# A change to a kernel

A Trainium2 kernel in raw Bass. Each change is traced through the code before it is run; then its result is given, and at the end why.

## The inputs

From the reference program:

~~~python
kernel_name = 'mk_audio_tower_d1_tok_audfeat512_r4_d1e34b'
~~~

The reference program's inputs, by name, type and shape:

~~~text
x: float32 [32, 256, 23]
L0_tok_W: float32 [128, 115]
L0_tok_b: float32 [128]
L0_tok_gamma: float32 [128]
L0_tok_beta: float32 [128]
L0_attn_W_dq: float32 [128, 64]
L0_attn_W_uq: float32 [64, 128]
L0_attn_W_qr: float32 [64, 16]
L0_attn_W_dkv: float32 [128, 85]
L0_attn_W_ukv: float32 [85, 256]
L0_attn_W_kr: float32 [128, 16]
L0_attn_W_o: float32 [128, 128]
L0_attn_q_ln_g: float32 [64]
L0_attn_q_ln_b: float32 [64]
L0_attn_kv_ln_g: float32 [85]
L0_attn_kv_ln_b: float32 [85]
L0_ffn_gw1: float32 [128, 64]
L0_ffn_gb1: float32 [64]
L0_ffn_gw2: float32 [64, 8]
L0_ffn_gb2: float32 [8]
L0_ffn_we1: float32 [8, 128, 256]
L0_ffn_be1: float32 [8, 256]
L0_ffn_we2: float32 [8, 256, 128]
L0_ffn_be2: float32 [8, 128]
~~~

## The kernel

This version passes the check below. Parts that the changes do not touch are left out, as marked.

~~~python
from contextlib import ExitStack
import numpy as np
import concourse.bass as bass
from concourse import mybir
F32 = mybir.dt.float32
F32R = mybir.dt.float32r
BF16 = mybir.dt.bfloat16
ALU = mybir.AluOpType
ACT = mybir.ActivationFunctionType
AX = mybir.AxisListType
B, T_IN, D_IN = 32, 256, 23
CTX = 5
T = T_IN - (CTX - 1)
TILE = T // 2
K_IN = CTX * D_IN
D = 128
N_TOK = B * T
CH = 2 * T
N_CH = N_TOK // CH
N_TILES = N_TOK // TILE
HEADS, DH, R = 8, 16, 2
DQ = DH + R
Q_PROJ, KV_PROJ = D // 2, 2 * D // 3
ROT = HEADS * R
EXPERTS, HID = 8, 256
EPS = 1e-5
SCALE = float(1.0 / np.sqrt(np.float32(DQ)))
STACK = 3 * DQ
SLOT = 64
TW = SLOT + STACK + 2
# ... lines 31 to 36 left out
def batches(n, top):
    return min(max(n, 0), top) if isinstance(n, int) else n
def before(b, parity):
    return (b - parity) // 2
def wait(eng, sem, value):
    if not isinstance(value, int) or value > 0:
        eng.wait_ge(sem, value)
def pipeline(eng, n, lag, step):
    head = lag + 2 - lag % 2
    for s in range(head):
        step(s, s % 2, lambda k, s=s: 0 <= s - k < n)
    with eng.Fori(head, n - 1, 2) as i:
        for p in range(2):
            step(i + p, p, lambda k: True)
    for s in range(n, n + lag):
        step(s, s % 2, lambda k, s=s: 0 <= s - k < n)
def build(nc, A, out):
    ctx = ExitStack()
    with ctx:
        def sb(name, shape, dt=F32, where=ctx):
            return where.enter_context(nc.sbuf_tensor(name, shape, dt))
        def sem(name):
            return ctx.enter_context(nc.semaphore(name))
        h = sb("h", [D, N_TOK])
        eye = sb("eye", [128, 128])
# ... lines 62 to 76 left out
        with early:
            def eb(name, shape, dt=F32):
                return sb(name, shape, dt, early)
            vecs = eb("vecs", [D, 16])
            bn = eb("bn", [D, N_CH, 6])
            bn_mv = eb("bn_mv", [D, 2])
            wdq = eb("wdq", [D, Q_PROJ])
            wdkv = eb("wdkv", [D, KV_PROJ + 1])
            wq_raw = eb("wq_raw", [Q_PROJ, D + 2 * ROT])
            wk_raw = eb("wk_raw", [KV_PROJ, 2 * D])
            wkr = eb("wkr", [D, 2 * ROT])
# ... lines 88 to 94 stand in the diff
            stat_lo = eb("stat_lo", [D, STAT_W], F32R)
            proj_hi = eb("proj_hi", [D, PROJ_W], F32R)
            proj_lo = eb("proj_lo", [D, PROJ_W], F32R)
            bias_row = eb("bias_row", [TILE, 2 * D + 2 * ROT])
            trig = eb("trig_sb", [TILE, 2, 4 * ROT])
            eye_bf = eb("eye_bf", [TILE, TILE], BF16)
            mask = eb("mask_sb", [TILE, 4, TILE], BF16)
            hs_hi = [eb(f"hs_hi{i}", [D, CH], F32R) for i in range(2)]
            hs_lo = [eb(f"hs_lo{i}", [D, CH], F32R) for i in range(2)]
            squares = [eb(f"squares{i}", [TILE, 4, STAT_W]) for i in range(2)]
            sums = eb("sums", [TILE, 3, N_TILES])
            varis = eb("varis", [TILE, 3, N_TILES])
# ... lines 107 to 113 stand in the diff
                    return sb(name, shape, dt, conv_mem)
                frames = cb("frames", [K_IN, B * T_IN])
                conv_w = cb("conv_w", [K_IN, D])
                ones = cb("ones", [128, TILE])
# ... lines 118 to 123 left out
            with ExitStack() as att_mem:
                def ab(name, shape, dt=F32):
                    return sb(name, shape, dt, att_mem)
                x_tok = [ab(f"x_tok{i}", [TILE, 2, 2, HEADS, DQ]) for i in range(2)]
                rope = [ab(f"rope{i}", [TILE, 2, 2, 2, ROT]) for i in range(2)]
                stack = [ab(f"stack{i}", [128, 2, 4, T], F32R) for i in range(2)]
                neg_max = [ab(f"neg_max{i}", [TILE, 2, 2, 4]) for i in range(2)]
                neg_max_t = [ab(f"neg_max_t{i}", [HEADS, T], F32R) for i in range(2)]
                p0 = [ab(f"p0_{i}", [TILE, 2, 4, T]) for i in range(2)]
                p1 = [ab(f"p1_{i}", [TILE, 2, 4, TILE]) for i in range(2)]
                o_sb = [ab(f"o_sb{i}", [D, 2, T]) for i in range(2)]
                o_rec = [ab(f"o_rec{i}", [TILE, 16, 1]) for i in range(2)]
                o_tok = [ab(f"o_tok{i}", [TILE, 2, D]) for i in range(2)]
                o_feat = [ab(f"o_feat{i}", [D, T]) for i in range(2)]
# ... lines 138 to 155 left out
        comb = [sb(f"comb{i}", [D, 4, EXPERTS, TILE]) for i in range(2)]
        ps = ctx.enter_context(nc.psum_tensor("ps", [128, 8, 512], F32))
        def bank(k, rows, cols, at=0):
            return ps[0:rows, k, at:at + cols]
# ... lines 160 to 180 stand in the diff
                   (wo_t[:, :], A["wo_t"]), (q_gb[:, :], A["q_gb"]), (kv_gb[:, :], A["kv_gb"])]
        CONSTS = [(eye[:, :], A["eye"]), (centre[:, :], A["centre"]), (trig[:, :, :], A["trig"]),
                  (eye_bf[:, :], A["eye_bf"]), (mask[:, :, :], A["mask"]), (rank[:, :], A["rank"])]
        FFN_IN = [(be1[:, :, :], A["be1"]), (be2[:, :], A["be2"]), (gw1[:, :], A["gw1"]),
                  (gb1[:, :], A["gb1"]), (gw2[:, :], A["gw2"])]
        v_flat = v_all[:, :, :, :].rearrange("p b t d -> p (b t d)")
# ... lines 187 to 191 left out
        def _(sp):
            sp.dma_start(conv_w[:, :], A["conv_w"]).then_inc(s_conv_in, 16)
            sp.dma_start(vecs[:, 0:3], A["vecs"]).then_inc(s_conv_in, 16)
            for i in range(CTX):
                n = B * T_IN - (CTX - 1)
                sp.dma_start(frames[i * D_IN:(i + 1) * D_IN, 0:n], A["x_t"][:, i:i + n]).then_inc(s_conv_in, 16)
            for dst, src in WEIGHTS:
                sp.dma_start(dst, src).then_inc(s_weights, 16)
            for dst, src in CONSTS:
                sp.dma_start(dst, src).then_inc(s_consts, 16)
            sp.dma_start(w1_raw, A["we1"]).then_inc(s_raw, 16)
            sp.dma_start(w2_raw, A["we2"]).then_inc(s_raw, 16)
# ... lines 204 to 217 stand in the diff
            n_comb = 4 * EXPERTS * TILE
            flat = scratch.rearrange("k t e i -> (k t e i)").rearrange("(a n) -> a n", a=1)
            def load_comb(c, p):
                sp.dma_start(comb[p][:, :, :, :].rearrange("p j e i -> p (j e i)"),
                             flat[:, bass.ds(c * n_comb, n_comb)].to_broadcast([D, n_comb]))\
                  .then_inc(s_comb_in[p], 16)
            def store(c, p):
                sp.wait_ge(s_total, EXPERTS * c + EXPERTS)
                sp.dma_start(out[:, bass.ds(c * CH, CH)], total[p][:, :]).then_inc(s_out[p], 16)
# ... lines 227 to 232 left out
            for c in range(N_CH - 2, N_CH):
                store(c, c % 2)
            for p in range(2):
# ... lines 236 to 247 stand in the diff
            def step(s, p, live):
                q = 1 - p
                if live(1):
                    b = s - 1
                    pool.wait_ge(s_scaled, 2 * b + 2)
# ... lines 253 to 255 left out
                    pool.tensor_tensor(x16, x16, qk_bias, ALU.add).then_inc(s_pool, 1)
# ... lines 257 to 259 left out
                    pool.tensor_tensor(rq, rq, r_bias, ALU.add).then_inc(s_pool, 1)
                    pool.wait_ge(s_pool, 3 * b + 2)
                    ra = rope[q][:, :, :, :, :].rearrange("p t s a r -> p (t s a r)")
                    pool.tensor_tensor(ra, ra, trig[:, :, :].rearrange("p t r -> p (t r)"), ALU.mult)\
                        .then_inc(s_pool, 1)
                    pool.wait_ge(s_pool, 3 * b + 3)
# ... lines 266 to 282 stand in the diff
            def add(c, p):
                for e in range(EXPERTS):
                    pool.wait_ge(s_part, EXPERTS * c + e + 1)
                    if e == 0:
                        wait(pool, s_out[p], 16 * before(c, p))
# ... lines 288 to 290 left out
                    pool.tensor_tensor(total[p][:, :], acc, part[e % 2][:, :], ALU.add).then_inc(s_total, 1)
# ... lines 292 to 297 left out
        def _(act):
# ... lines 299 to 305 left out
            act.activation(stat_hi[:, :], bank(4, D, STAT_W), ACT.Identity).then_inc(s_fold_hi, 1)
            act.activation(proj_hi[:, :], bank(5, D, PROJ_W), ACT.Identity).then_inc(s_fold_hi, 1)
            act.wait_ge(s_bn, N_CH + 2)
            act.activation(vecs[:, 4:5], vecs[:, 3:4], ACT.Sqrt).then_inc(s_bn_sqrt, 1)
            def stats(s, p, live):
                if live(0):
                    act.wait_ge(s_normed, s + 1)
                    wait(act, s_stat, s - 1)
                    act.activation(hs_hi[p][:, :], h[:, bass.ds(s * CH, CH)], ACT.Identity).then_inc(s_hs_hi, 1)
                if live(2):
                    c = s - 2
                    act.wait_ge(s_stat, c + 1)
                    wait(act, s_sums, c - 1)
                    act.activation(squares[p][:, :, :], ps[0:TILE, 4 * p:4 * p + 4, 0:STAT_W], ACT.Square)\
                        .then_inc(s_square, 1)
# ... lines 321 to 388 stand in the diff
                    act.wait_ge(s_cen, s)
                    wait(act, s_chain2, 6 * (s - 2))
                    act.activation(sq2[q][:, :, :], bank(CEN + q, TILE, 4 * D).rearrange("p (a b) -> p a b", a=4),
# ... lines 392 to 409 left out
            def gelu(c):
                for e in range(EXPERTS):
                    n = EXPERTS * c + e
                    for half in range(2):
                        act.wait_ge(s_up, 2 * n + half + 1)
# ... lines 415 to 421 left out
        def _(dve):
# ... lines 423 to 435 left out
            dve.wait_ge(s_pool_c, 2)
# ... lines 437 to 453 left out
            link(V.tensor_copy(yk_t[:, :], bank(6, KV_PROJ, D, D)))
            dve.wait_ge(s_fold, 2)
            V.tensor_copy(v_bias[:, :], bank(7, D, 1, 300)).then_inc(s_fold_lo, 1)
# ... lines 457 to 462 stand in the diff
                    V.bn_stats(bn[:, bass.ds(i + k, 1), :].rearrange("p a b -> p (a b)"),
                               h[:, bass.ds((i + k) * CH, CH)]).then_inc(s_bn, 1)
            dve.wait_ge(s_fold_hi, 2)
            V.tensor_tensor(stat_lo[:, :], bank(4, D, STAT_W), stat_hi[:, :].bitcast(F32), ALU.subtract)\
                .then_inc(s_fold_lo, 1)
            V.tensor_tensor(proj_lo[:, :], bank(5, D, PROJ_W), proj_hi[:, :].bitcast(F32), ALU.subtract)\
                .then_inc(s_fold_lo, 1)
# ... lines 470 to 472 left out
            V.tensor_scalar(vecs[:, 3:4], bn_mv[:, 1:2], EPS, None, ALU.add).then_inc(s_bn, 1)
# ... lines 474 to 478 left out
            def stats(s, p, live):
                q = 1 - p
                if live(0):
                    hc = h[:, bass.ds(s * CH, CH)]
                    V.tensor_scalar(hc, hc, vecs[:, 8:9], vecs[:, 10:11], ALU.mult, ALU.add).then_inc(s_normed, 1)
                if live(1):
# ... lines 485 to 487 left out
                    V.tensor_tensor(hs_lo[q][:, :], h[:, bass.ds(c * CH, CH)], hs_hi[q][:, :].bitcast(F32),
                                    ALU.subtract).then_inc(s_hs_lo, 1)
                if live(2):
                    c = s - 2
                    dve.wait_ge(s_square, c + 1)
                    for k, (at, n) in enumerate(((0, D), (D, Q_PROJ), (D + Q_PROJ, KV_PROJ))):
                        last = V.tensor_reduce(sums[:, k, bass.ds(4 * c, 4)], squares[p][:, :, at:at + n],
                                               AX.X, ALU.add)
                    last.then_inc(s_sums, 1)
# ... lines 497 to 502 left out
            V.scalar_tensor_tensor(varis[:, 2, :], sums[:, 2, :], 1.0 / KV_PROJ, rwork[:, 0, :],
                                   op0=ALU.mult, op1=ALU.add).then_inc(s_root, 1)
            dve.wait_ge(s_raw, 32)
            dve.wait_ge(s_ffn_in, 16 * len(FFN_IN))
            for hi, lo, raw in ((W1_HI, W1_LO, w1_raw), (W2_HI, W2_LO, w2_raw), (gw1_hi[:, :], gw1_lo[:, :], gw1[:, :])):
                link(V.tensor_copy(hi, raw), s_wsplit)
                link(V.tensor_tensor(lo, raw, hi.bitcast(F32), ALU.subtract), s_wsplit)
            dve.wait_ge(s_root, 2)
            rsqrt_from_root(varis[:, :, :], rstd[:, :, :], sums[:, :, :], rwork[:, :, :], s_prep)
            r_all = sums
            def per_token(k, b, shape):
# ... lines 514 to 594 stand in the diff
                    wait(dve, s_cen, s - 1)
                    if not isinstance(s, int) or s < 2:
                        dve.wait_ge(s_resid, B)
                    V.tensor_copy(hn[p][:, :], h[:, bass.ds(s * CH, CH)]).then_inc(s_hn, 1)
                if live(1):
                    c = s - 1
                    dve.wait_ge(s_sq2, c + 1)
                    V.tensor_reduce(st2[q][:, 0, :], sq2[q][:, :, :], AX.X, ALU.add).then_inc(s_chain2, 1)
# ... lines 603 to 605 left out
                if live(2):
                    c = s - 2
                    dve.wait_ge(s_xh, c + 1)
                    V.tensor_tensor(xl[:, bass.ds(c * CH, CH)], bank(XT + p, D, CH),
                                    xh[:, bass.ds(c * CH, CH)].bitcast(F32), ALU.subtract).then_inc(s_xl, 1)
                if live(1):
# ... lines 612 to 614 left out
                    V.reciprocal(r, root).then_inc(s_chain2, 1)
                    dve.wait_ge(s_chain2, 6 * c + 2)
                    V.tensor_tensor(w, r, r, ALU.mult).then_inc(s_chain2, 1)
                    dve.wait_ge(s_chain2, 6 * c + 3)
                    V.tensor_tensor(w, w, v, ALU.mult).then_inc(s_chain2, 1)
# ... lines 620 to 665 left out
            def split(n, e):
                for half in range(2):
                    dve.wait_ge(s_gelu, 2 * n + half + 1)
                    if half == 0:
                        wait(dve, s_down, n - 1)
                    V.tensor_copy(act_hi[e % 2][:, half, :], act_f[e % 2][:, half, :]).then_inc(s_act_hi, 1)
                    dve.wait_ge(s_act_hi, 2 * n + half + 1)
                    V.tensor_tensor(act_lo[e % 2][:, half, :], act_f[e % 2][:, half, :],
                                    act_hi[e % 2][:, half, :].bitcast(F32), ALU.subtract).then_inc(s_split, 1)
# ... lines 675 to 697 left out
        def _(pe):
            mm = nc.tensor.matmul
# ... lines 700 to 714 left out
            mm(bank(7, D, 1, 300), wk_raw[:, D:], kv_gb[:, 1:2], start=True, stop=True).then_inc(s_fold, 1)
            pe.wait_ge(s_fold_lo, 1)
            mm(bank(6, D, 1, 300), wo_t[:, :], v_bias[:, :], start=True, stop=True).then_inc(s_fold, 1)
# ... lines 718 to 728 left out
            def three(dst, w_hi, w_lo, x_hi, x_lo, first=True, last=True):
                mm(dst, w_hi, x_hi, start=first, stop=False)
                mm(dst, w_hi, x_lo, start=False, stop=False)
                return mm(dst, w_lo, x_hi, start=False, stop=last)
            def stats(s, p, live):
                if live(1):
                    c, q = s - 1, 1 - p
# ... lines 736 to 742 stand in the diff
                                     stat_hi[:, :], stat_lo[:, :])
                    last.then_inc(s_stat, 1)
            pipeline(pe, N_CH, 2, stats)
            def score(b, u, p):
                half, k = u % 2, u // 2
                at, rows = SLOT * half, slice(SLOT * half, SLOT * half + STACK)
                wait(pe, s_max, 6 * b + u - 1)
                if k == 0:
                    dst = bank(S + half, TILE, 4 * TILE).rearrange("p (a b) -> p a b", a=4)
                    for j in range(4):
                        mm(dst[:, j], stack[p][rows, 0, j, 0:TILE], stack[p][rows, 1, j, 0:TILE],
                           start=j == 0, stop=False, skip_group_check=True)
                    mm(dst, eye_bf[:, :], mask[:, :, :], start=False, stop=True, skip_group_check=True)\
                        .then_inc(s_score, 1)
                else:
                    dst = bank(S + half, TILE, 2 * T).rearrange("p (a b) -> p a b", a=2)
                    for j in range(2):
                        m = 2 * k - 2 + j
                        mm(dst[:, j], stack[p][rows, 0, m, TILE:], stack[p][rows, 1, m, :],
                           start=j == 0, stop=False, skip_group_check=True)
                    mm(dst[:, :, TILE:], eye_bf[:, :], mask[:, 0:2, :], start=False, stop=True,
                       skip_group_check=True).then_inc(s_score, 1)
            def score_t(b, u, q):
                half, k = u % 2, u // 2
                rows = slice(SLOT * half, SLOT * half + STACK + 1)
                if u == 0:
                    pe.wait_ge(s_m_dma[q], 32 * (before(b, q) + 1))
                wait(pe, s_exp, 6 * b + u - 1)
                if k == 0:
                    dst = bank(P + half, TILE, 4 * TILE).rearrange("p (a b) -> p a b", a=4)
                    for j in range(4):
                        last = mm(dst[:, j], stack[q][rows, 1, j, TILE:], stack[q][rows, 0, j, TILE:],
                                  start=True, stop=True)
                else:
                    dst = bank(P + half, TILE, 2 * T).rearrange("p (a b) -> p a b", a=2)
                    for j in range(2):
                        m = 2 * k - 2 + j
                        last = mm(dst[:, j], stack[q][rows, 1, m, 0:TILE], stack[q][rows, 0, m, :],
                                  start=True, stop=True)
# ... lines 782 to 867 stand in the diff
                    pe.wait_ge(s_hn, s + 1)
                    wait(pe, s_xn, s - 1)
                    for j in range(4):
                        last = mm(bank(CEN + p, TILE, D, j * D), hn[p][:, j * TILE:j * TILE + TILE], centre[:, :],
                                  start=True, stop=True)
                    last.then_inc(s_cen, 1)
                if live(2):
# ... lines 875 to 877 left out
                    for j in range(4):
                        last = nc.tensor.transpose(bank(XT + p, D, TILE, j * TILE), xn[p][:, j, :],
                                                   eye[0:TILE, 0:TILE])
                    last.then_inc(s_xt, 1)
                if live(3):
# ... lines 883 to 885 left out
                    three(bank(GATE + q, 64, CH), gw1_hi[:, :], gw1_lo[:, :], xh[:, bass.ds(c * CH, CH)],
                          xl[:, bass.ds(c * CH, CH)]).then_inc(s_gate, 1)
                if live(4):
                    c = s - 4
                    pe.wait_ge(s_gh, c + 1)
                    if not isinstance(s, int) or c < 2:
                        pe.wait_ge(s_pool_c, N_POOL_C)
                    for j in range(4):
                        last = mm(ps[0:TILE, LOGIT, bass.ds(4 * EXPERTS * c + EXPERTS * j, EXPERTS)],
# ... lines 895 to 903 left out
            def down(n, e):
                wait(pe, s_part, n - 1)
                for half in range(2):
                    pe.wait_ge(s_split, 2 * n + half + 1)
                    last = three(bank(DOWN + e % 2, D, CH), w2_hi[:, e, half, :], w2_lo[:, e, half, :],
# ... lines 909 to 914 left out
            for k in range(2 * EXPERTS):
                unit(0, k, k >= 2)
                if k == 1:
                    pe.wait_ge(s_router, R_END)
                    flat = rt[2][:, :, :].rearrange("p t e -> p (t e)")
                    for j in range(4):
                        last = nc.tensor.transpose(bank(CT, 128, TILE, j * TILE), flat[:, 128 * j:128 * j + 128],
# ... lines 922 to 967 left out
~~~

## The check

Each version is built for the chip and then run in the instruction-level simulator with its race detector on. The run must end, and the outputs must be finite and agree with the reference within bounds. A version can fail by a data race, a semaphore race, a deadlock, NaN or inf, wrong values, a read of memory that it has not written, or a refusal by the build. The simulator fills memory that was never written with NaN and refuses most reads of bytes that still belong to an earlier tile.

## Change 1, to the kernel above

~~~diff
--- before.py
+++ after.py
@@ -88,7 +88,9 @@
             wo_t = eb("wo_t", [D, D])
             q_gb = eb("q_gb", [Q_PROJ, 2])
             kv_gb = eb("kv_gb", [KV_PROJ, 2])
-            cell = eb("cell", [1, 2])
+            cell = eb("cell", [TILE, 2])
+            held = eb("held", [1, 2])
+            eye_r = eb("eye_r", [TILE, TILE], F32R)
             v_bias = eb("v_bias", [D, 1])
             o_bias = eb("o_bias", [D, 1])
             stat_hi = eb("stat_hi", [D, STAT_W], F32R)
@@ -107,7 +109,7 @@
             rstd = eb("rstd", [TILE, 3, N_TILES])
             rwork = eb("rwork", [TILE, 3, N_TILES])
             v_all = eb("v_all", [128, B, 2, D])
-            slots = [eb(f"slots{i}", [TILE, 2, 2, HEADS, SLOT]) for i in range(2)]
+            slots = [eb(f"slots{i}", [TILE, 2, 2, HEADS, SLOT], F32R) for i in range(2)]
             v_ones = [eb(f"v_ones{i}", [TILE, 2, HEADS, 32]) for i in range(2)]
             with ExitStack() as conv_mem:
                 def cb(name, shape, dt=F32):
@@ -160,21 +162,22 @@
         (s_conv_in, s_consts, s_weights, s_ffn_in, s_raw, s_pool_c, s_prep, s_fold, s_fold_hi, s_fold_lo,
          s_conv, s_relu, s_bn, s_bn_sqrt, s_normed, s_hs_hi, s_hs_lo, s_stat, s_square, s_sums, s_root,
          s_rstd, s_hi, s_lo, s_proj, s_scaled, s_pool, s_rope, s_slot_hi, s_slot_lo, s_tr, s_tr_act,
-         s_tr_dve, s_score, s_max, s_mt, s_mt_out, s_m_dma0, s_m_dma1, s_st, s_exp, s_masked, s_v_ones,
+         s_tr_dve, s_score, s_max, s_mt, s_mt_out, s_m_dma0, s_m_dma1, s_st, s_exp, s_masked, s_v_ones, s_v,
          s_pv, s_o_out, s_ot, s_rec, s_o_norm, s_nt, s_nt_out, s_wo, s_resid, s_hn, s_cen, s_sq2, s_chain2,
          s_var2, s_root2, s_xn, s_xt, s_xh, s_xl, s_gate, s_gh, s_logit, s_router, s_rexp, s_ct, s_ct_out,
          s_scratch, s_comb_in0, s_comb_in1, s_up, s_gelu, s_act_hi, s_split, s_down, s_part, s_total,
-         s_out0, s_out1, s_wsplit) = (sem(n) for n in (
+         s_out0, s_out1, s_wsplit, s_cell) = (sem(n) for n in (
             "s_conv_in s_consts s_weights s_ffn_in s_raw s_pool_c s_prep s_fold s_fold_hi s_fold_lo "
             "s_conv s_relu s_bn s_bn_sqrt s_normed s_hs_hi s_hs_lo s_stat s_square s_sums s_root "
             "s_rstd s_hi s_lo s_proj s_scaled s_pool s_rope s_slot_hi s_slot_lo s_tr s_tr_act s_tr_dve "
-            "s_score s_max s_mt s_mt_out s_m_dma0 s_m_dma1 s_st s_exp s_masked s_v_ones s_pv s_o_out "
+            "s_score s_max s_mt s_mt_out s_m_dma0 s_m_dma1 s_st s_exp s_masked s_v_ones s_v s_pv s_o_out "
             "s_ot s_rec s_o_norm s_nt s_nt_out s_wo s_resid s_hn s_cen s_sq2 s_chain2 s_var2 s_root2 "
             "s_xn s_xt s_xh s_xl s_gate s_gh s_logit s_router s_rexp s_ct s_ct_out s_scratch "
             "s_comb_in0 s_comb_in1 s_up s_gelu s_act_hi s_split s_down s_part s_total s_out0 s_out1 "
-            "s_wsplit").split())
+            "s_wsplit s_cell").split())
         s_m_dma, s_comb_in, s_out = (s_m_dma0, s_m_dma1), (s_comb_in0, s_comb_in1), (s_out0, s_out1)
         Y, S, P, M0, M1 = 0, 2, 4, 6, 7
+        TR = (M0, Y)
         CEN, XT, GATE, LOGIT, CT, UP, DOWN = 0, 2, 4, 6, 7, 0, 4
         WEIGHTS = [(wdq[:, :], A["wdq"]), (wdkv[:, 0:KV_PROJ], A["wdkv"]), (wq_raw[:, 0:D], A["wuq"]),
                    (wq_raw[:, D:D + ROT], A["wqr"]), (wk_raw[:, :], A["wukv"]), (wkr[:, 0:ROT], A["wkr"]),
@@ -204,14 +207,14 @@
             for dst, src in FFN_IN:
                 sp.dma_start(dst, src).then_inc(s_ffn_in, 16)
             def move_max(s, p, live):
-                if live(2):
-                    b = s - 2
+                if live(4):
+                    b = s - 4
                     wait(sp, s_mt_out, b + 1)
                     for half in range(2):
                         row = SLOT * half + STACK
                         sp.dma_start(stack[p][row:row + 1, 0, :, :].bitcast(F32),
                                      neg_max_t[p][4 * half:4 * half + 4, :].bitcast(F32)).then_inc(s_m_dma[p], 16)
-            pipeline(sp, B, 4, move_max)
+            pipeline(sp, B, 6, move_max)
             sp.wait_ge(s_ct_out, 1)
             sp.dma_start(scratch.rearrange("k t e i -> (t e) k i"), comb_t[:, :, :]).then_inc(s_scratch, 16)
             sp.wait_ge(s_scratch, 16)
@@ -236,12 +239,17 @@
                 sp.wait_ge(s_out[p], 16 * (N_CH // 2))
         @block.gpsimd
         def _(pool):
-            pool.memset(cell[:, :], 0.0)
+            pool.memset(held[:, :], 0.0)
+            pool.memset(cell[:, 0:1], 0.0).then_inc(s_cell, 1)
+            pool.memset(cell[:, 1:2], 1.0).then_inc(s_cell, 1)
+            pool.wait_ge(s_cell, 2)
             pool.memset(ones[:, :], 1.0).then_inc(s_pool_c, 1)
             pool.memset(wdkv[:, KV_PROJ:KV_PROJ + 1], 0.0).then_inc(s_pool_c, 1)
             for p in range(2):
-                pool.memset(slots[p][:, :, 0, :, :], 0.0).then_inc(s_pool_c, 1)
-                pool.memset(slots[p][:, :, 1, :, :], 1.0).then_inc(s_pool_c, 1)
+                for side in range(2):
+                    fill = cell[:, side:side + 1].rearrange("p (a b c) -> p a b c", a=1, b=1)
+                    pool.tensor_copy(slots[p][:, :, side, :, STACK:],
+                                     fill.to_broadcast([TILE, 2, HEADS, SLOT - STACK])).then_inc(s_pool_c, 1)
                 pool.memset(v_ones[p][:, :, :, DH:], 1.0).then_inc(s_pool_c, 1)
             pool.wait_ge(s_fold_lo, 4)
             pool.wait_ge(s_consts, 16 * len(CONSTS))
@@ -266,17 +274,17 @@
                     rr = rope[q][:, :, :, :, :].rearrange("p t s a (h r) -> p (t s) a h r", r=R)
                     pool.tensor_tensor(x_tok[q][:, :, :, :, DH:].rearrange("p t s h r -> p (t s) h r"),
                                        rr[:, :, 0], rr[:, :, 1], ALU.add).then_inc(s_rope, 1)
-                if live(3):
-                    b = s - 3
-                    for i, (units, t) in enumerate(((2, p1[q][:, :, :, :]), (6, p0[q][:, :, :, 0:TILE]))):
+                if live(4):
+                    b = s - 4
+                    for i, (units, t) in enumerate(((2, p1[p][:, :, :, :]), (6, p0[p][:, :, :, 0:TILE]))):
                         wait(pool, s_masked, 2 * b + i)
                         pool.wait_ge(s_exp, 6 * b + units)
-                        pool.tensor_tensor(cell[:, 0:1], cell[:, 1:2], cell[:, 1:2], ALU.mult)
+                        pool.tensor_tensor(held[:, 0:1], held[:, 1:2], held[:, 1:2], ALU.mult)
                         v = t.rearrange("p a b q -> p (a b) q")
                         pool.affine_select(out=v, in_=v, compare_op=ALU.is_ge, fill=0.0, base=0,
                                            pattern=[[0, HEADS], [1, TILE]], channel_multiplier=-1)\
                             .then_inc(s_masked, 1)
-            pipeline(pool, B, 4, step)
+            pipeline(pool, B, 6, step)
             pool.wait_ge(s_resid, B)
             for p in range(2):
                 pool.memset(gh[p][64:65, :], 1.0).then_inc(s_pool_c, 1)
@@ -321,68 +329,64 @@
             pipeline(act, N_CH, 2, stats)
             act.wait_ge(s_root, 1)
             act.activation(rstd[:, :, :], varis[:, :, :], ACT.Sqrt).then_inc(s_root, 1)
-            def exp(b, u, q):
+            def exp(b, u, p):
                 half, k = u % 2, u // 2
                 act.wait_ge(s_st, 6 * b + u + 1)
                 if u == 0:
                     wait(act, s_pv, b - 1)
                 if k == 0:
-                    dst, src = p1[q][:, half, :, :], bank(P + half, TILE, 4 * TILE)
+                    dst, src = p1[p][:, half, :, :], bank(P + half, TILE, 4 * TILE)
                 else:
-                    dst, src = p0[q][:, half, 2 * k - 2:2 * k, :], bank(P + half, TILE, 2 * T)
+                    dst, src = p0[p][:, half, 2 * k - 2:2 * k, :], bank(P + half, TILE, 2 * T)
                 src = src.rearrange("p (a b) -> p a b", a=4 if k == 0 else 2)
                 act.activation(dst, src, ACT.Exp, scale=SCALE).then_inc(s_exp, 1)
+            def move_stack(b, side, q):
+                act.wait_ge(s_tr, 4 * b + 2 * side + 1)
+                if side == 0:
+                    wait(act, s_st, 6 * (b - 1))
+                act.activation(stack[q][0:TW, side, :, 0:TILE],
+                               bank(TR[side], TW, 4 * TILE).rearrange("p (a b) -> p a b", a=4),
+                               ACT.Identity).then_inc(s_tr_act, 1)
             def attention(s, p, live):
                 q = 1 - p
+                if live(4):
+                    b = s - 4
+                    act.wait_ge(s_mt, b + 1)
+                    wait(act, s_m_dma[p], 16 * 2 * before(b, p))
+                    act.activation(neg_max_t[p][:, :], bank(S, HEADS, T), ACT.Identity).then_inc(s_mt_out, 1)
+                if live(6):
+                    b = s - 6
+                    act.wait_ge(s_nt, b + 1)
+                    wait(act, s_wo, b - 1)
+                    act.activation(o_feat[p][:, :], bank(S + 1, D, T), ACT.Identity).then_inc(s_nt_out, 1)
+                if live(3):
+                    move_stack(s - 3, 0, q)
+                    move_stack(s - 3, 1, q)
+                if live(5):
+                    b = s - 5
+                    act.wait_ge(s_pv, b + 1)
+                    wait(act, s_ot, b - 1)
+                    act.activation(o_sb[q][:, :, :], bank(M0, D, 2 * T).rearrange("p (a b) -> p a b", a=2),
+                                   ACT.Identity).then_inc(s_o_out, 1)
                 if live(2):
                     b = s - 2
-                    for side in range(2):
-                        act.wait_ge(s_tr, 4 * b + 2 * side + 1)
-                        if side == 0:
-                            wait(act, s_st, 6 * (b - 1))
-                        act.activation(stack[p][0:TW, side, :, 0:TILE],
-                                       bank(M0, TW, 4 * TILE).rearrange("p (a b) -> p a b", a=4),
-                                       ACT.Identity).then_inc(s_tr_act, 1)
-                if live(4):
-                    b = s - 4
-                    act.wait_ge(s_pv, b + 1)
-                    wait(act, s_ot, b - 1)
-                    act.activation(o_sb[p][:, :, :], bank(M0, D, 2 * T).rearrange("p (a b) -> p a b", a=2),
-                                   ACT.Identity).then_inc(s_o_out, 1)
-                if live(3):
-                    exp(s - 3, 0, q)
-                    exp(s - 3, 1, q)
-                if live(4):
-                    b = s - 4
-                    act.wait_ge(s_nt, b + 1)
-                    wait(act, s_wo, b - 1)
-                    act.activation(o_feat[p][:, :], bank(M0, D, T), ACT.Identity).then_inc(s_nt_out, 1)
-                if live(3):
-                    exp(s - 3, 2, q)
-                if live(1):
-                    b = s - 1
                     act.wait_ge(s_rope, b + 1)
                     wait(act, s_tr, 4 * (b - 1))
-                    sl = slots[q][:, :, :, :, :].bitcast(F32R)
+                    sl = slots[p]
                     act.activation(sl[:, :, :, :, 0:DQ].rearrange("p t s h d -> p (t s h) d"),
-                                   x_tok[q][:, :, :, :, :].rearrange("p t s h d -> p (t s h) d"),
+                                   x_tok[p][:, :, :, :, :].rearrange("p t s h d -> p (t s h) d"),
                                    ACT.Identity).then_inc(s_slot_hi, 1)
                     for side in range(2):
                         at = DQ * (1 + side)
-                        act.activation(sl[:, :, side, :, at:at + DQ], x_tok[q][:, :, side, :, :],
+                        act.activation(sl[:, :, side, :, at:at + DQ], x_tok[p][:, :, side, :, :],
                                        ACT.Identity).then_inc(s_slot_hi, 1)
-                if live(3):
-                    for u in range(3, 6):
-                        exp(s - 3, u, q)
+                if live(4):
+                    for u in range(6):
+                        exp(s - 4, u, p)
                 if live(0):
                     wait(act, s_proj, s - 1)
                     act.activation(hs_hi[p][:, 0:T], h[:, bass.ds(s * T, T)], ACT.Identity).then_inc(s_hi, 1)
-                if live(2):
-                    b = s - 2
-                    act.wait_ge(s_mt, b + 1)
-                    wait(act, s_m_dma[p], 32 * before(b, p))
-                    act.activation(neg_max_t[p][:, :], bank(M0, HEADS, T), ACT.Identity).then_inc(s_mt_out, 1)
-            pipeline(act, B, 4, attention)
+            pipeline(act, B, 6, attention)
             def gate(s, p, live):
                 q = 1 - p
                 if live(1):
@@ -457,6 +461,8 @@
             V.tensor_copy(bias_row[:, :], bank(7, TILE, 2 * D + 2 * ROT)).then_inc(s_fold_lo, 1)
             dve.wait_ge(s_fold, 3)
             V.tensor_copy(o_bias[:, :], bank(6, D, 1, 300)).then_inc(s_fold_lo, 1)
+            dve.wait_ge(s_consts, 16 * len(CONSTS))
+            V.tensor_copy(eye_r[:, :], eye[0:TILE, 0:TILE]).then_inc(s_fold_lo, 1)
             with dve.Fori(0, N_CH - 3, 4) as i:
                 for k in range(4):
                     dve.wait_ge(s_relu, i + k + 1)
@@ -514,81 +520,90 @@
                 v = r_all[:, k, bass.ds(2 * b, 2)]
                 return (v.rearrange("p (t a) -> p t a", a=1) if len(shape) == 3 else
                         v.rearrange("p (t a c) -> p t a c", a=1, c=1)).to_broadcast(shape)
+            def scale(b, q):
+                dve.wait_ge(s_proj, b + 1)
+                wait(dve, s_slot_hi, 3 * (b - 1))
+                y = ps[0:TILE, Y:Y + 2, :]
+                wide = [TILE, 2, HEADS, DH]
+                for side in range(2):
+                    V.tensor_tensor(x_tok[q][:, :, side, :, 0:DH],
+                                    y[:, :, side * D:side * D + D].rearrange("p t (h d) -> p t h d", d=DH),
+                                    per_token(1 + side, b, wide), ALU.mult)
+                for side in range(2):
+                    at = 3 * D + 2 * ROT * side
+                    V.tensor_tensor(rope[q][:, :, side, :, :].rearrange("p t a r -> p t (a r)"),
+                                    y[:, :, at:at + 2 * ROT], per_token(1 - side, b, [TILE, 2, 2 * ROT]),
+                                    ALU.mult).then_inc(s_scaled, 1)
+                V.tensor_tensor(v_all[0:TILE, bass.ds(b, 1), :, :].rearrange("p b t d -> p (b t) d"),
+                                y[:, :, 2 * D:3 * D], per_token(2, b, [TILE, 2, D]), ALU.mult).then_inc(s_v, 1)
+            def neg_maximum(b, u, q):
+                half, k = u % 2, u // 2
+                dve.wait_ge(s_score, 6 * b + u + 1)
+                if u == 0:
+                    wait(dve, s_mt, b - 1)
+                if k == 0:
+                    dst, src = neg_max[q][:, 0, half, :], bank(S + half, TILE, 4 * TILE)
+                else:
+                    dst, src = neg_max[q][:, 1, half, 2 * k - 2:2 * k], bank(S + half, TILE, 2 * T)
+                src = src.rearrange("p (a b) -> p a b", a=4 if k == 0 else 2)
+                V.tensor_reduce(dst, src, AX.X, ALU.max, negate=True).then_inc(s_max, 1)
             def attention(s, p, live):
                 q = 1 - p
-                if live(2):
-                    b = s - 2
+                if live(4):
+                    b = s - 4
+                    dve.wait_ge(s_v, b + 1)
+                    wait(dve, s_pv, b - 1)
+                    V.tensor_copy(v_ones[p][:, :, :, 0:DH].rearrange("p t h d -> p (t h) d"),
+                                  v_all[0:TILE, bass.ds(b, 1), :, :].rearrange("p b t (h d) -> p (b t h) d", d=DH))\
+                        .then_inc(s_v_ones, 1)
+                if live(3):
+                    b = s - 3
                     for side in range(2):
                         dve.wait_ge(s_tr, 4 * b + 2 * side + 2)
                         if side == 0:
                             wait(dve, s_st, 6 * (b - 1))
-                        V.tensor_copy(stack[p][0:TW, side, :, TILE:],
-                                      bank(M1, TW, 4 * TILE).rearrange("p (a b) -> p a b", a=4))\
+                        V.tensor_copy(stack[q][0:TW, side, :, TILE:],
+                                      bank(TR[side] + 1, TW, 4 * TILE).rearrange("p (a b) -> p a b", a=4))\
                             .then_inc(s_tr_dve, 1)
-                if live(1):
-                    b = s - 1
-                    dve.wait_ge(s_proj, b + 1)
-                    wait(dve, s_slot_hi, 3 * (b - 1))
-                    y = ps[0:TILE, Y:Y + 2, :]
-                    wide = [TILE, 2, HEADS, DH]
-                    for side in range(2):
-                        V.tensor_tensor(x_tok[q][:, :, side, :, 0:DH],
-                                        y[:, :, side * D:side * D + D].rearrange("p t (h d) -> p t h d", d=DH),
-                                        per_token(1 + side, b, wide), ALU.mult)
-                    V.tensor_tensor(v_all[0:TILE, bass.ds(b, 1), :, :].rearrange("p b t d -> p (b t) d"),
-                                    y[:, :, 2 * D:3 * D], per_token(2, b, [TILE, 2, D]), ALU.mult)
-                    for side in range(2):
-                        at = 3 * D + 2 * ROT * side
-                        V.tensor_tensor(rope[q][:, :, side, :, :].rearrange("p t a r -> p t (a r)"),
-                                        y[:, :, at:at + 2 * ROT], per_token(1 - side, b, [TILE, 2, 2 * ROT]),
-                                        ALU.mult).then_inc(s_scaled, 1)
-                if live(4):
-                    b = s - 4
-                    dve.wait_ge(s_ot, b + 1)
-                    o = bank(M1, TILE, 512).rearrange("p (a c) -> p a c", c=32)
-                    V.reciprocal(o_rec[p][:, :, :], o[:, :, DH:DH + 1]).then_inc(s_rec, 1)
-                    dve.wait_ge(s_rec, b + 1)
-                    wait(dve, s_nt, b - 1)
-                    V.tensor_tensor(o_tok[p][:, :, :].rearrange("p t (a d) -> p (t a) d", d=DH), o[:, :, 0:DH],
-                                    o_rec[p][:, :, :].to_broadcast([TILE, 16, DH]), ALU.mult).then_inc(s_o_norm, 1)
-                if live(3):
-                    b = s - 3
-                    dve.wait_ge(s_scaled, 2 * b + 2)
-                    wait(dve, s_pv, b - 1)
-                    V.tensor_copy(v_ones[q][:, :, :, 0:DH].rearrange("p t h d -> p (t h) d"),
-                                  v_all[0:TILE, bass.ds(b, 1), :, :].rearrange("p b t (h d) -> p (b t h) d", d=DH))\
-                        .then_inc(s_v_ones, 1)
-                for u in range(6):
-                    if live(2):
-                        b, half, k = s - 2, u % 2, u // 2
-                        dve.wait_ge(s_score, 6 * b + u + 1)
-                        if u == 0:
-                            wait(dve, s_mt, b - 1)
-                        if k == 0:
-                            dst, src = neg_max[p][:, 0, half, :], bank(S + half, TILE, 4 * TILE)
-                        else:
-                            dst, src = neg_max[p][:, 1, half, 2 * k - 2:2 * k], bank(S + half, TILE, 2 * T)
-                        src = src.rearrange("p (a b) -> p a b", a=4 if k == 0 else 2)
-                        V.tensor_reduce(dst, src, AX.X, ALU.max, negate=True).then_inc(s_max, 1)
-                    if u == 4 and live(4):
-                        b = s - 4
-                        dve.wait_ge(s_wo, b + 1)
-                        hb = h[:, bass.ds(b * T, T)]
-                        V.scalar_tensor_tensor(hb, bank(M1, D, T), o_bias[:, :], hb, op0=ALU.add, op1=ALU.add)\
-                            .then_inc(s_resid, 1)
-                if live(1):
-                    b = s - 1
+                if live(6):
+                    b = s - 6
+                    dve.wait_ge(s_wo, b + 1)
+                    hb = h[:, bass.ds(b * T, T)]
+                    V.scalar_tensor_tensor(hb, bank(M1, D, T), o_bias[:, :], hb, op0=ALU.add, op1=ALU.add)\
+                        .then_inc(s_resid, 1)
+                if live(2):
+                    b = s - 2
                     dve.wait_ge(s_slot_hi, 3 * b + 1)
                     for side in range(2):
                         at = DQ * (2 - side)
-                        V.tensor_tensor(slots[q][:, :, side, :, at:at + DQ], x_tok[q][:, :, side, :, :],
-                                        slots[q][:, :, side, :, 0:DQ], ALU.subtract).then_inc(s_slot_lo, 1)
+                        V.tensor_tensor(slots[p][:, :, side, :, at:at + DQ], x_tok[p][:, :, side, :, :],
+                                        slots[p][:, :, side, :, 0:DQ].bitcast(F32), ALU.subtract).then_inc(s_slot_lo, 1)
+                if live(3):
+                    neg_maximum(s - 3, 0, q)
+                    neg_maximum(s - 3, 1, q)
+                if live(1):
+                    scale(s - 1, q)
+                if live(3):
+                    neg_maximum(s - 3, 2, q)
+                    neg_maximum(s - 3, 3, q)
+                if live(5):
+                    b = s - 5
+                    dve.wait_ge(s_ot, b + 1)
+                    o = bank(M1, TILE, 512).rearrange("p (a c) -> p a c", c=32)
+                    V.reciprocal(o_rec[q][:, :, :], o[:, :, DH:DH + 1]).then_inc(s_rec, 1)
+                    dve.wait_ge(s_rec, b + 1)
+                    wait(dve, s_nt, b - 1)
+                    V.tensor_tensor(o_tok[q][:, :, :].rearrange("p t (a d) -> p (t a) d", d=DH), o[:, :, 0:DH],
+                                    o_rec[q][:, :, :].to_broadcast([TILE, 16, DH]), ALU.mult).then_inc(s_o_norm, 1)
+                if live(3):
+                    neg_maximum(s - 3, 4, q)
+                    neg_maximum(s - 3, 5, q)
                 if live(0):
                     dve.wait_ge(s_hi, s + 1)
                     wait(dve, s_proj, s - 1)
                     V.tensor_tensor(hs_lo[p][:, 0:T], h[:, bass.ds(s * T, T)], hs_hi[p][:, 0:T].bitcast(F32),
                                     ALU.subtract).then_inc(s_lo, 1)
-            pipeline(dve, B, 4, attention)
+            pipeline(dve, B, 6, attention)
             def norm(s, p, live):
                 q = 1 - p
                 if live(0):
@@ -736,7 +751,7 @@
                     pe.wait_ge(s_hs_lo, c + 1)
                     wait(pe, s_square, c - 1)
                     if not isinstance(s, int) or s < 4:
-                        pe.wait_ge(s_fold_lo, 5)
+                        pe.wait_ge(s_fold_lo, 6)
                     for j in range(4):
                         t = slice(j * TILE, j * TILE + TILE)
                         last = three(bank(4 * q + j, TILE, STAT_W), hs_hi[q][:, t], hs_lo[q][:, t],
@@ -782,86 +797,88 @@
                 last.then_inc(s_st, 1)
             def attention(s, p, live):
                 q = 1 - p
-                if live(2):
-                    b = s - 2
+                if live(4):
+                    b = s - 4
+                    pe.wait_ge(s_max, 6 * b + 6)
+                    for t in range(2):
+                        last = nc.tensor.transpose(bank(S, HEADS, TILE, t * TILE),
+                                                   neg_max[p][:, t, :, :].rearrange("p a b -> p (a b)"),
+                                                   eye[0:TILE, 0:TILE])
+                    last.then_inc(s_mt, 1)
+                if live(6):
+                    b = s - 6
+                    pe.wait_ge(s_o_norm, b + 1)
+                    for t in range(2):
+                        last = nc.tensor.transpose(bank(S + 1, D, TILE, t * TILE), o_tok[p][:, t, :],
+                                                   eye[0:TILE, 0:TILE])
+                    last.then_inc(s_nt, 1)
+                if live(3):
+                    b = s - 3
                     pe.wait_ge(s_slot_hi, 3 * b + 3)
                     pe.wait_ge(s_slot_lo, 2 * b + 2)
+                    wait(pe, s_o_out, b - 2)
+                    wait(pe, s_o_norm, b - 2)
+                    wait(pe, s_scaled, 2 * batches(b + 2, B))
                     for side in range(2):
                         for t in range(2):
-                            if t == 0:
-                                wait(pe, *((s_mt_out, b) if side == 0 else (s_tr_act, 2 * b + 1)))
-                            else:
-                                wait(pe, *((s_resid, b - 2) if side == 0 else (s_tr_dve, 2 * b + 1)))
                             for j in range(4):
-                                src = slots[p][:, t, side, 2 * j:2 * j + 2, :].rearrange("p h d -> p (h d)")
-                                last = nc.tensor.transpose(bank(M0 + t, TW, TILE, j * TILE), src[:, 0:TW],
-                                                           eye[0:TILE, 0:TILE])
+                                src = slots[q][:, t, side, 2 * j:2 * j + 2, :].rearrange("p h d -> p (h d)")
+                                last = mm(bank(TR[side] + t, D, TILE, j * TILE), src, eye_r[:, :], start=True, stop=True)
                             last.then_inc(s_tr, 1)
-                if live(4):
-                    b = s - 4
+                if live(5):
+                    b = s - 5
                     pe.wait_ge(s_masked, 2 * b + 2)
                     pe.wait_ge(s_v_ones, b + 1)
-                    wait(pe, s_tr_act, 2 * batches(s - 1, B))
-                    if not live(2):
-                        wait(pe, s_mt_out, batches(s - 2, B))
-                        wait(pe, s_nt_out, b)
+                    wait(pe, *((s_tr_act, 2 * (s - 3) + 1) if live(3) else (s_o_out, b)))
                     o = bank(M0, D, 2 * T).rearrange("p (g t) -> p g t", g=2)
                     for g in range(2):
                         for j in range(4):
-                            mm(o[32 * j:32 * j + 32, g], v_ones[p][:, 0, 4 * g + j, :], p0[p][:, g, j, :],
+                            mm(o[32 * j:32 * j + 32, g], v_ones[q][:, 0, 4 * g + j, :], p0[q][:, g, j, :],
                                start=g == 0, stop=False, skip_group_check=True)
                         for j in range(4):
-                            last = mm(o[32 * j:32 * j + 32, g, TILE:], v_ones[p][:, 1, 4 * g + j, :],
-                                      p1[p][:, g, j, :], start=False, stop=True, skip_group_check=True)
+                            last = mm(o[32 * j:32 * j + 32, g, TILE:], v_ones[q][:, 1, 4 * g + j, :],
+                                      p1[q][:, g, j, :], start=False, stop=True, skip_group_check=True)
                     last.then_inc(s_pv, 1)
+                if live(6):
+                    b = s - 6
+                    pe.wait_ge(s_nt_out, b + 1)
+                    if live(3):
+                        pe.wait_ge(s_tr_dve, 2 * (s - 3) + 1)
+                    mm(bank(M1, D, T), wo_t[:, :], o_feat[p][:, :], start=True, stop=True).then_inc(s_wo, 1)
+                if live(3):
+                    pe.wait_ge(s_tr_act, 2 * (s - 3) + 2)
+                    pe.wait_ge(s_tr_dve, 2 * (s - 3) + 2)
+                    if live(4):
+                        pe.wait_ge(s_mt_out, s - 3)
+                    score(s - 3, 0, q)
+                    if live(6):
+                        pe.wait_ge(s_nt_out, s - 5)
+                    score(s - 3, 1, q)
                 if live(1):
                     b = s - 1
                     pe.wait_ge(s_lo, b + 1)
                     wait(pe, s_scaled, 2 * b)
+                    wait(pe, s_v, b)
                     for t in range(2):
                         tt = slice(t * TILE, t * TILE + TILE)
                         last = three(bank(Y + t, TILE, PROJ_W), hs_hi[q][:, tt], hs_lo[q][:, tt],
                                      proj_hi[:, :], proj_lo[:, :])
                     last.then_inc(s_proj, 1)
-                if live(4):
-                    b = s - 4
-                    pe.wait_ge(s_o_out, b + 1)
-                    wait(pe, s_tr_dve, 2 * batches(s - 1, B))
-                    if not live(2):
+                for u in range(6):
+                    if live(3) and u >= 2:
+                        score(s - 3, u, q)
+                    if live(4):
+                        score_t(s - 4, u, p)
+                    if u == 2 and live(5):
+                        b = s - 5
+                        pe.wait_ge(s_o_out, b + 1)
                         wait(pe, s_resid, b)
-                    for t in range(2):
-                        for g in range(2):
-                            last = nc.tensor.transpose(bank(M1, TILE, D, (2 * t + g) * D),
-                                                       o_sb[p][:, g, t * TILE:t * TILE + TILE], eye[:, :])
-                    last.then_inc(s_ot, 1)
-                for u in range(6):
-                    if live(2):
-                        if u == 0:
-                            pe.wait_ge(s_tr_act, 2 * (s - 2) + 2)
-                            pe.wait_ge(s_tr_dve, 2 * (s - 2) + 2)
-                        score(s - 2, u, p)
-                    if live(3):
-                        score_t(s - 3, u, q)
-                    if u == 1 and live(4):
-                        b = s - 4
-                        pe.wait_ge(s_o_norm, b + 1)
                         for t in range(2):
-                            last = nc.tensor.transpose(bank(M0, D, TILE, t * TILE), o_tok[p][:, t, :],
-                                                       eye[0:TILE, 0:TILE])
-                        last.then_inc(s_nt, 1)
-                    if u == 4 and live(4):
-                        b = s - 4
-                        pe.wait_ge(s_nt_out, b + 1)
-                        mm(bank(M1, D, T), wo_t[:, :], o_feat[p][:, :], start=True, stop=True).then_inc(s_wo, 1)
-                if live(2):
-                    b = s - 2
-                    pe.wait_ge(s_max, 6 * b + 6)
-                    for t in range(2):
-                        last = nc.tensor.transpose(bank(M0, HEADS, TILE, t * TILE),
-                                                   neg_max[p][:, t, :, :].rearrange("p a b -> p (a b)"),
-                                                   eye[0:TILE, 0:TILE])
-                    last.then_inc(s_mt, 1)
-            pipeline(pe, B, 4, attention)
+                            for g in range(2):
+                                last = nc.tensor.transpose(bank(M1, TILE, D, (2 * t + g) * D),
+                                                           o_sb[q][:, g, t * TILE:t * TILE + TILE], eye[:, :])
+                        last.then_inc(s_ot, 1)
+            pipeline(pe, B, 6, attention)
             def gate(s, p, live):
                 q = 1 - p
                 if live(0):
~~~

### Trace

1. The diff, hunk by hunk.
- Buffers: `cell` grows to [TILE, 2]; `held` [1, 2] and `eye_r` [TILE, TILE] F32R are new; `slots` becomes F32R.
- Semaphores and banks: `s_v`, `s_cell`, `TR = (M0, Y)` = (6, 0).
- SP: `move_max` moves to lag 4 and its pipeline to 6.
- Pool: constants go into `slots[..., STACK:]`; masking moves to lag 4 and uses `held`.
- ACT: `move_stack` is new; the attention body is reordered, with exp at lag 4.
- DVE: `eye_r` copy on `s_fold_lo`; `scale` and `neg_maximum` split out, with the v multiply last under `s_v`; reordered.
- PE: `s_fold_lo` wait 5 to 6; slot transposes become matmuls against `eye_r`, side 1 landing in banks 0 and 1; attention reordered.

2. Loop driver: lag 6 gives head = 8, so s = 0..7 are unrolled, `Fori(8, 31, 2)` covers 8..31, and the tail is 32..37. Parity: even lags use p, odd lags q. Lag 3 buffers use q, lag 4 use p, lag 5 use q, on every engine. Consistent.

3. Setup. Is every column of `slots` written before the matmul reads 128 of them? DQ = 18 and STACK = 54. ACT writes 0:18 and, by side, 18:36 or 36:54; DVE writes the remaining third; Pool fills 54:64 from `cell` column `side`. Both `cell` memsets increment `s_cell`, and Pool waits for 2. `s_pool_c` still gets three increments per p, so its total stands. `held` is zeroed whole before use.

4. `s_fold_lo` order on DVE: v_bias 1, bias_row 2, o_bias 3, eye_r 4, stat_lo 5, proj_lo 6. PE's wait of 6 covers stat_lo, proj_lo and `eye_r`. Pool's wait of 4 now comes before stat_lo, but bias_row (2) still precedes it. `eye` has arrived by `dve.wait_ge(s_consts, ...)`.

5. Operands: stationary [126, 128] F32R, moving [126, 126] F32R, output [128, 126], four side by side = 504 fp32 columns, within one 512-column bank. The copies take 0:TW = 120 rows. Growth is about 0.5 KiB per partition; the total cannot be formed because allocations are left out.

6. Banks M0 and M1. At step s, side 0 of batch s-3 writes 6 and 7 after `s_o_out` and `s_o_norm` reach s-5, which covers o_sb and o_rec reads for batch s-6. PV into 6 waits `s_tr_act` 2(s-3)+1; wo into 7 waits `s_tr_dve` 2(s-3)+1; ot into 7 waits `s_resid` s-5, covering wo of s-6. These close.

7. Banks S and S+1. mt of batch s-4 writes bank 2 after `s_max` 6(s-4)+6; score 0 waits `s_mt_out` s-3. nt writes bank 3 after the same `s_max` wait, or an earlier one in the tail; score 1 waits `s_nt_out` s-5. Closed.

8. Banks Y and Y+1 are now shared by proj and the side 1 transposes. Proj of batch s-1 follows `s_tr_act` and `s_tr_dve` at 2(s-3)+2, so the side 1 result has been copied out. The other direction: does the side 1 write wait for all of `scale`'s reads? The guard is `wait(pe, s_scaled, 2 * batches(b + 2, B))`. In `scale` the order is two x_tok multiplies, two rope multiplies with `.then_inc(s_scaled, 1)`, then the v multiply reading `y[:, :, 2 * D:3 * D]` with `.then_inc(s_v, 1)`. So `s_scaled` reaches its target with the v read of that batch still to come.

9. Does another wait cover it? For s >= 4, PE first passes `s_max` 6(s-4)+6. That increment is `neg_maximum(s-4, 5)` of DVE step s-1, queued after `scale(s-2)`. VectorE is strict FIFO according to the Trainium skill's tensor engine page, and the increment fires on completion, so the v read of batch s-2 lies behind it. A middle trip, s = 10: `s_max` 42 comes after `scale(8)`. The last, s = 34: `scale(31)` ran in step 32. Both closed.

10. First trip, s = 3, b = 0. `live(4)` and `live(6)` are false, so neither the `s_max` nor the `s_o_norm` route exists. The waits are `s_slot_hi` 3, `s_slot_lo` 2 and `s_scaled` 4; the two with b-2 = -2 are skipped. DVE step 2 runs slot_lo(0), then `scale(1)`, then hs_lo(2). `s_slot_lo` 2 precedes `scale(1)`; `s_scaled` 4 comes from its second rope multiply. The v multiply of batch 1 reads banks 0 and 1, columns 256:384, after that.

11. Do earlier PE waits reach it? Step 2's proj(1) waited `s_v` 1, which is batch 0 only. `s_lo` 3, which would follow the v read, is waited in step 3's proj, after the transposes. `s_slot_hi` 3 depends on batch 0's rope, not on the v read of batch 1. So PE writes bank 0 columns 0:504 (j = 2 covers 252:378) and then bank 1, while DVE may still read v. Eight side 0 matmuls stand in between; they give time, not order. The bytes overlap, and the Trainium skill's PSUM page makes two engines in one bank and quadrant a collision.

12. Could the engines cycle? Step s on PE needs `s_max` and `s_o_norm` from step s-1, ACT's slots from s-1 and Pool's mask from s-1. Within a step: tr, move_stack and the DVE stack copy, PV, o_sb, wo, resid, score 0 and 1, neg_maximum 0 and 1, proj, scale, then the remaining units, with ot at u = 2 before o_rec. mt_out is first on ACT, so the row DMA can precede `score_t`. No cycle.

13. Buffer reuse: stack by `s_st` 6(b-1), p0 and p1 by `s_pv` b-1, v_ones by `s_pv`, slots by `s_tr` 4(b-1), x_tok by `s_slot_hi` 3(b-1), o_tok by `s_nt`, neg_max_t by `s_m_dma[p]`. All count through batch b-2.

14. Weighing: arithmetic, counts and the steady state hold. The one opening is s = 3, where the side 1 transposes into banks 0 and 1 wait on `s_scaled` although the last read of those banks signals `s_v`. The missing order is present on every schedule; the actual overlap in time depends on how long side 0 takes. The forecast is a data race on PSUM banks 0 and 1.

Verdict before the run: it fails with a data race (chance of passing: 17 in 100).

### Result

The version failed with a data race.

~~~text
PsumBankConflict: PSUM bank conflict (core 0): PE WRITE(ps) and the earlier DVE READ(ps) both use PSUM bank 0, partitions 0-31, and nothing orders them: the earlier instruction is DVE instruction #157 and engine PE is only synchronized with DVE instructions through #156.
Prior Instruction I-1671 : DVE TensorTensor out=[dt.float32@v_all_set+256:[[8192, 126], [1, 256]]] in=[dt.float32@ps_set+256:[[4096, 126], [512, 2], [1, 128]], dt.float32@sums_set+130:[[192, 126], [1, 2], [0, 128]]] op=AluOpType.mult  update:S[s_v]++1
Current Instruction I-3240 :  PE Matmult out=[dt.float32@ps_set:[[4096, 128], [1, 126]]] in=[dt.float32r@eye_r_set:[[126, 126], [1, 126]], dt.float32r@slots0_set+512:[[2048, 126], [1, 128]]] start_tensor_calc=True stop_tensor_calc=True tile_size=(128, 128) tile_position=(0, 0) 
~~~

## Trying a fix

Steps 8, 10 and 11 found it: DVE #157 (I-1671) is the v multiply of batch 1, reading columns from 256 and signalling `s_v`; PE's I-3240 writes bank 0 at s = 3, synchronized with DVE only through #156. The slot matmuls must wait for `s_v` too.

~~~diff
--- before.py
+++ after.py
@@ -820,4 +820,5 @@
                     wait(pe, s_o_norm, b - 2)
                     wait(pe, s_scaled, 2 * batches(b + 2, B))
+                    wait(pe, s_v, batches(b + 2, B))
                     for side in range(2):
                         for t in range(2):
~~~

At s = 3 the new wait asks for `s_v` 2, which instruction #157 itself raises, so both side 1 banks follow the read. The tail is capped at 32. No cycle arises: `scale(s-2)` needs only the projection of step s-1 and earlier work, and the next `s_v` increment follows this step's projection. Banks 2, 3, 6 and 7 close on a recount. The remaining risk is a later fault that this early stop hid. Chance of passing: 85 in 100.

The patched version passed the check.

The run confirms that the added `s_v` wait closes the race and that no other fault lay behind it in the check; the patched version was not run on a chip. It cures the fault. The kept `wait(pe, s_scaled, 2 * batches(b + 2, B))` is now implied, because `s_v` follows it on DVE. The patch only delays the slot matmuls until the v multiply is done, and keeps the rest of the change.

## Why change 1 failed

The deciding rule is in the message: a PE write must be ordered after the earlier DVE read of the same bank and partitions. The Trainium skill's PSUM page agrees: a TensorE write and a VectorE read in one bank and quadrant at the same time raise an error and corrupt the read.

Before the change the v multiply stood ahead of the rope multiplies, so `s_scaled` covered it, and both sides were transposed into M0 and M1.

On a chip the results can be wrong when the two overlap in time; this was not run there.

The trace in hindsight. The forecast was right. Steps 8 to 11 decided it, and they hold: step 8 found the wait on the wrong semaphore, step 9 showed `s_max` closing it from s = 4, and steps 10 and 11 left s = 3 open. The patched version keeps the other changed lines, and its pass agrees with steps 3 to 7, 12 and 13 as far as the check reaches: fill, fold counts, operands, banks, cycle and reuse. The space total that step 5 could not form fits, since that version was built. Whether the two accesses overlap in time on a chip stays open.

To carry over. When a change moves a PSUM read behind the increment that used to stand for it, or lets a new writer into that bank, check that some wait of the writer reaches the last read, through that read's own increment or one that can only come after it, as `s_max` does here from s = 4. Check the first pipeline trips separately, where waits from older batches are not yet live.
